# Separate transposed-input buffer for the first graph-attention chunk, overlapped with the tail of the second attention layer

A Trainium2 kernel in raw Bass, reviewed for correctness before it was run.

## The reference

~~~python
import numpy as np
import jax
import jax.numpy as jnp
def _softmax(x, axis=-1):
    return jax.nn.softmax(x, axis=axis)
def _gelu(x):
    return jax.nn.gelu(x, approximate=True)
def _silu(x):
    return jax.nn.silu(x)
def _sigmoid(x):
    return jax.nn.sigmoid(x)
def _layernorm(x, axis=-1, eps=1e-05):
    m = jnp.mean(x, axis=axis, keepdims=True)
    v = jnp.var(x, axis=axis, keepdims=True)
    return (x - m) / jnp.sqrt(v + eps)
def _scatter_add(tgt, idx, src, axis=0):
    return tgt.at[idx].add(src)
def _segment_sum(src, seg, n):
    return jax.ops.segment_sum(src, seg, n)
kernel_name = 'mk_adj_preln_d4_adj_r2_3ebd68'
def setup_inputs(seed: int=0):
    np.random.seed(seed)
    _w = jnp.asarray
    def _rec_inputs():
        import jax
        import jax.numpy as jnp
        _gk = jax.random.key(seed)
        x = -0.0002928 + 1 * jax.random.normal(jax.random.fold_in(_gk, 1), (128, 64, 256), jnp.float32)
        _a = jax.random.bernoulli(jax.random.fold_in(_gk, 2), 0.0625, (64, 64))
        _a = jnp.logical_or(_a, jnp.swapaxes(_a, -1, -2))
        _a = jnp.logical_or(_a, jnp.eye(64, dtype=bool))
        _af = _a.astype(jnp.float32)
        adj = _af
        return (x, adj)
    x, adj = _rec_inputs()
    def _L0_gnn_setup():
        import jax, jax.numpy as jnp
        import numpy as np
        B, N, D, H = (4, 1024, 256, 8)
        HD = D // H
        key = jax.random.key(seed)
        ks = jax.random.split(key, 10)
        x = jax.random.normal(ks[0], (B, N, D), dtype=jnp.float32)
        adj = (jax.random.uniform(ks[1], (N, N)) < 0.1).astype(jnp.float32)
        s = 1.0 / np.sqrt(D)
        Wq = jax.random.normal(ks[2], (D, D), dtype=jnp.float32) * s
        Wk = jax.random.normal(ks[3], (D, D), dtype=jnp.float32) * s
        Wv = jax.random.normal(ks[4], (D, D), dtype=jnp.float32) * s
        Wo = jax.random.normal(ks[5], (D, D), dtype=jnp.float32) * s
        bq = jnp.zeros((D,), jnp.float32)
        bk = jnp.zeros((D,), jnp.float32)
        bv = jnp.zeros((D,), jnp.float32)
        bo = jnp.zeros((D,), jnp.float32)
        return {'x': x, 'adj': adj, 'Wq': Wq, 'bq': bq, 'Wk': Wk, 'bk': bk, 'Wv': Wv, 'bv': bv, 'Wo': Wo, 'bo': bo}
    _L0_gnn_all = _L0_gnn_setup()
    _L0_gnn_in = {k: v for k, v in _L0_gnn_all.items() if k in ('Wq', 'bq', 'Wk', 'bk', 'Wv', 'bv', 'Wo', 'bo')}
    del _L0_gnn_all
    def _L1_gnn_setup():
        import jax, jax.numpy as jnp
        import numpy as np
        B, N, D, H = (16, 1025, 256, 8)
        LN_EPS = 1e-05
        def _make_mask(key, n):
            n_proto = n - 1
            adj = jax.random.bernoulli(key, 0.03, (n_proto, n_proto)).astype(jnp.float32)
            adj = jnp.clip(adj + adj.T + jnp.eye(n_proto, dtype=jnp.float32), 0.0, 1.0)
            mask = jnp.zeros((n, n), dtype=jnp.float32)
            mask = mask.at[0, :].set(1.0).at[:, 0].set(1.0)
            mask = mask.at[1:, 1:].set(adj)
            return mask
        key = jax.random.key(seed)
        ks = jax.random.split(key, 7)
        s = 1.0 / np.sqrt(D)
        return {'x': jax.random.normal(ks[0], (B, N, D), dtype=jnp.float32), 'w_qkv': jax.random.uniform(ks[1], (D, 3 * D), dtype=jnp.float32, minval=-s, maxval=s), 'w_proj': jax.random.uniform(ks[2], (D, D), dtype=jnp.float32, minval=-s, maxval=s), 'b_proj': jnp.zeros((D,), dtype=jnp.float32), 'ln_gamma': jnp.ones((D,), dtype=jnp.float32), 'ln_beta': jnp.zeros((D,), dtype=jnp.float32), 'attn_mask': _make_mask(ks[3], N)}
    _L1_gnn_all = _L1_gnn_setup()
    _L1_gnn_in = {k: v for k, v in _L1_gnn_all.items() if k in ('w_qkv', 'w_proj', 'b_proj', 'ln_gamma', 'ln_beta')}
    del _L1_gnn_all
    def _L2_gnn_setup():
        import jax, jax.numpy as jnp
        import numpy as np
        ALPHA = 0.2
        key = jax.random.key(seed)
        k0, k1, k2, k3 = jax.random.split(key, 4)
        B, N, C, F = (64, 512, 256, 256)
        x = jax.random.normal(k0, (B, N, C), dtype=jnp.float32)
        W = jax.random.normal(k1, (C, F), dtype=jnp.float32) * (1.414 / np.sqrt(C + F))
        a = jax.random.normal(k2, (2 * F, 1), dtype=jnp.float32) * (1.414 / np.sqrt(2 * F + 1))
        beta = jnp.ones((1,), dtype=jnp.float32)
        mask = (jax.random.uniform(k3, (N, N)) < 0.3).astype(jnp.float32)
        return {'x': x, 'W': W, 'a': a, 'beta': beta, 'mask': mask}
    _L2_gnn_all = _L2_gnn_setup()
    _L2_gnn_in = {k: v for k, v in _L2_gnn_all.items() if k in ('W', 'a', 'beta')}
    del _L2_gnn_all
    def _L3_gnn_setup():
        import jax, jax.numpy as jnp
        import numpy as np
        B, N, D, T = (64, 128, 256, 3)
        def _lin(v, W, b):
            return jnp.einsum('...i,oi->...o', v, W) + b
        key = jax.random.key(seed)
        ks = jax.random.split(key, 12)
        s2 = 1.0 / np.sqrt(2 * D)
        s1 = 1.0 / np.sqrt(D)
        return {'x': jax.random.normal(ks[0], (B, N, D), jnp.float32), 'in_mat': jax.random.uniform(ks[1], (N, N), jnp.float32) / N, 'out_mat': jax.random.uniform(ks[2], (N, N), jnp.float32) / N, 'w3_w': jax.random.normal(ks[3], (D, 2 * D), jnp.float32) * s2, 'w3_b': jnp.zeros((D,), jnp.float32), 'u3_w': jax.random.normal(ks[4], (D, D), jnp.float32) * s1, 'u3_b': jnp.zeros((D,), jnp.float32), 'w4_w': jax.random.normal(ks[5], (D, 2 * D), jnp.float32) * s2, 'w4_b': jnp.zeros((D,), jnp.float32), 'w5_w': jax.random.normal(ks[6], (D, 2 * D), jnp.float32) * s2, 'w5_b': jnp.zeros((D,), jnp.float32), 'u5_w': jax.random.normal(ks[7], (D, D), jnp.float32) * s1, 'u5_b': jnp.zeros((D,), jnp.float32)}
    _L3_gnn_all = _L3_gnn_setup()
    _L3_gnn_in = {k: v for k, v in _L3_gnn_all.items() if k in ('w3_w', 'w3_b', 'u3_w', 'u3_b', 'w4_w', 'w4_b', 'w5_w', 'w5_b', 'u5_w', 'u5_b')}
    del _L3_gnn_all
    return {'x': x, 'adj': adj, 'L0_gnn_Wq': _L0_gnn_in['Wq'], 'L0_gnn_bq': _L0_gnn_in['bq'], 'L0_gnn_Wk': _L0_gnn_in['Wk'], 'L0_gnn_bk': _L0_gnn_in['bk'], 'L0_gnn_Wv': _L0_gnn_in['Wv'], 'L0_gnn_bv': _L0_gnn_in['bv'], 'L0_gnn_Wo': _L0_gnn_in['Wo'], 'L0_gnn_bo': _L0_gnn_in['bo'], 'L1_gnn_w_qkv': _L1_gnn_in['w_qkv'], 'L1_gnn_w_proj': _L1_gnn_in['w_proj'], 'L1_gnn_b_proj': _L1_gnn_in['b_proj'], 'L1_gnn_ln_gamma': _L1_gnn_in['ln_gamma'], 'L1_gnn_ln_beta': _L1_gnn_in['ln_beta'], 'L2_gnn_W': _L2_gnn_in['W'], 'L2_gnn_a': _L2_gnn_in['a'], 'L2_gnn_beta': _L2_gnn_in['beta'], 'L3_gnn_w3_w': _L3_gnn_in['w3_w'], 'L3_gnn_w3_b': _L3_gnn_in['w3_b'], 'L3_gnn_u3_w': _L3_gnn_in['u3_w'], 'L3_gnn_u3_b': _L3_gnn_in['u3_b'], 'L3_gnn_w4_w': _L3_gnn_in['w4_w'], 'L3_gnn_w4_b': _L3_gnn_in['w4_b'], 'L3_gnn_w5_w': _L3_gnn_in['w5_w'], 'L3_gnn_w5_b': _L3_gnn_in['w5_b'], 'L3_gnn_u5_w': _L3_gnn_in['u5_w'], 'L3_gnn_u5_b': _L3_gnn_in['u5_b']}
def reference(x, adj, L0_gnn_Wq, L0_gnn_bq, L0_gnn_Wk, L0_gnn_bk, L0_gnn_Wv, L0_gnn_bv, L0_gnn_Wo, L0_gnn_bo, L1_gnn_w_qkv, L1_gnn_w_proj, L1_gnn_b_proj, L1_gnn_ln_gamma, L1_gnn_ln_beta, L2_gnn_W, L2_gnn_a, L2_gnn_beta, L3_gnn_w3_w, L3_gnn_w3_b, L3_gnn_u3_w, L3_gnn_u3_b, L3_gnn_w4_w, L3_gnn_w4_b, L3_gnn_w5_w, L3_gnn_w5_b, L3_gnn_u5_w, L3_gnn_u5_b):
    import jax
    import jax.numpy as jnp
    def _L0_gnn_ref(x, adj, Wq, bq, Wk, bk, Wv, bv, Wo, bo):
        import jax, jax.numpy as jnp
        import numpy as np
        B, N, D, H = (4, 1024, 256, 8)
        HD = D // H
        b, n, d = x.shape
        q = (x @ Wq + bq).reshape(b, n, H, HD)
        k = (x @ Wk + bk).reshape(b, n, H, HD)
        v = (x @ Wv + bv).reshape(b, n, H, HD)
        scores = jnp.einsum('bqhd,bkhd->bhqk', q, k) / jnp.sqrt(jnp.float32(HD))
        scores = scores + (1.0 - adj)[None, None, :, :] * -1000000000.0
        attn = jax.nn.softmax(scores, axis=-1)
        out = jnp.einsum('bhqk,bkhd->bqhd', attn, v).reshape(b, n, d)
        return out @ Wo + bo
    def _L1_gnn_ref(x, w_qkv, w_proj, b_proj, ln_gamma, ln_beta, attn_mask):
        import jax, jax.numpy as jnp
        import numpy as np
        B, N, D, H = (16, 1025, 256, 8)
        LN_EPS = 1e-05
        def _make_mask(key, n):
            n_proto = n - 1
            adj = jax.random.bernoulli(key, 0.03, (n_proto, n_proto)).astype(jnp.float32)
            adj = jnp.clip(adj + adj.T + jnp.eye(n_proto, dtype=jnp.float32), 0.0, 1.0)
            mask = jnp.zeros((n, n), dtype=jnp.float32)
            mask = mask.at[0, :].set(1.0).at[:, 0].set(1.0)
            mask = mask.at[1:, 1:].set(adj)
            return mask
        b, n, d = x.shape
        hd = d // H
        scale = hd ** (-0.5)
        qkv = (x @ w_qkv).reshape(b, n, 3, H, hd).transpose(2, 0, 3, 1, 4)
        q, k, v = (qkv[0], qkv[1], qkv[2])
        attn = jnp.einsum('bhnd,bhmd->bhnm', q, k) * scale
        attn = jnp.where(attn_mask[None, None] == 0, -jnp.inf, attn)
        attn = jax.nn.softmax(attn, axis=-1)
        o = jnp.einsum('bhnm,bhmd->bhnd', attn, v).transpose(0, 2, 1, 3).reshape(b, n, d)
        o = o @ w_proj + b_proj
        mu = jnp.mean(o, axis=-1, keepdims=True)
        var = jnp.mean(jnp.square(o - mu), axis=-1, keepdims=True)
        ln = (o - mu) * jax.lax.rsqrt(var + LN_EPS) * ln_gamma + ln_beta
        return o + ln
    def _L2_gnn_ref(x, W, a, beta, mask):
        import jax, jax.numpy as jnp
        import numpy as np
        ALPHA = 0.2
        F_ = W.shape[1]
        h = jnp.einsum('bnc,cf->bnf', x, W)
        a1, a2 = (a[:F_, 0], a[F_:, 0])
        s1 = jnp.einsum('bnf,f->bn', h, a1)
        s2 = jnp.einsum('bnf,f->bn', h, a2)
        e = jax.nn.leaky_relu(s1[:, :, None] + s2[:, None, :], negative_slope=ALPHA)
        e = e * mask[None, :, :]
        att = jax.nn.softmax(e, axis=2)
        h_prime = jnp.einsum('bij,bjf->bif', att, h)
        return jax.nn.elu(h_prime + beta * h)
    def _L3_gnn_ref(x, in_mat, out_mat, w3_w, w3_b, u3_w, u3_b, w4_w, w4_b, w5_w, w5_b, u5_w, u5_b):
        import jax, jax.numpy as jnp
        import numpy as np
        B, N, D, T = (64, 128, 256, 3)
        def _lin(v, W, b):
            return jnp.einsum('...i,oi->...o', v, W) + b
        h = x
        for _ in range(T):
            a_in = jnp.einsum('nm,bmd->bnd', in_mat, h)
            a_out = jnp.einsum('nm,bmd->bnd', out_mat, h)
            av = jnp.concatenate([a_in, a_out], axis=-1)
            z = jax.nn.sigmoid(_lin(av, w3_w, w3_b) + _lin(h, u3_w, u3_b))
            r = jax.nn.sigmoid(_lin(av, w4_w, w4_b) + _lin(h, u3_w, u3_b))
            hv = jnp.tanh(_lin(av, w5_w, w5_b) + _lin(r * h, u5_w, u5_b))
            h = (1.0 - z) * h + z * hv
        return h
    h = jnp.maximum(_layernorm(x, axis=-1), 0.0)
    x = x + _L0_gnn_ref(h, adj, L0_gnn_Wq, L0_gnn_bq, L0_gnn_Wk, L0_gnn_bk, L0_gnn_Wv, L0_gnn_bv, L0_gnn_Wo, L0_gnn_bo)
    h = jnp.maximum(_layernorm(x, axis=-1), 0.0)
    x = x + _L1_gnn_ref(h, L1_gnn_w_qkv, L1_gnn_w_proj, L1_gnn_b_proj, L1_gnn_ln_gamma, L1_gnn_ln_beta, adj)
    h = jnp.maximum(_layernorm(x, axis=-1), 0.0)
    x = x + _L2_gnn_ref(h, L2_gnn_W, L2_gnn_a, L2_gnn_beta, adj)
    h = jnp.maximum(_layernorm(x, axis=-1), 0.0)
    x = x + _L3_gnn_ref(h, adj, adj, L3_gnn_w3_w, L3_gnn_w3_b, L3_gnn_u3_w, L3_gnn_u3_b, L3_gnn_w4_w, L3_gnn_w4_b, L3_gnn_w5_w, L3_gnn_w5_b, L3_gnn_u5_w, L3_gnn_u5_b)
    return x
_drawn_inputs = setup_inputs
def setup_inputs(seed=0):
    import zlib
    import numpy as np
    out = dict(_drawn_inputs(seed))
    spreads = {'L0_gnn_bq': (0.0, 0.778),
     'L0_gnn_bk': (0.0, 0.8),
     'L0_gnn_bv': (0.0, 0.1),
     'L0_gnn_bo': (0.0, 0.1),
     'L1_gnn_b_proj': (0.0, 0.1),
     'L1_gnn_ln_gamma': (1.0, 0.2),
     'L1_gnn_ln_beta': (0.0, 0.1),
     'L3_gnn_w3_b': (0.0, 0.356),
     'L3_gnn_u3_b': (0.0, 0.447),
     'L3_gnn_w4_b': (0.0, 0.8),
     'L3_gnn_w5_b': (0.0, 0.278),
     'L3_gnn_u5_b': (0.0, 0.1)}
    factors = {'L2_gnn_a': 7.924}
    for name, (base, spread) in spreads.items():
        noise = np.random.default_rng([zlib.crc32(name.encode()), seed]).standard_normal(out[name].shape)
        drawn = base * np.exp(spread * noise) if base else spread * noise
        out[name] = jnp.asarray(drawn.astype(out[name].dtype))
    for name, factor in factors.items():
        out[name] = (out[name] * factor).astype(out[name].dtype)
    return out
~~~

## The kernel before

This version failed with a data race:

~~~text
RaceCondition: Single-core race (core 0)
WRITE(g_hT_hi_150) without proper synchronization with prior op READ(hT_hi_108) which is PE instruction #6863, but this WRITE is only synchronized with PE instructions through #6850.
Prior Instruction I-10206 :  PE Matmult out=[dt.float32@ring_set+1536:[[2048, 128], [1, 512]]] in=[dt.float32r@hT_hi_108_set:[[1024, 128], [1, 512]], dt.float32r@w1q_lo_84_set+128:[[512, 128], [1, 128]]] start_tensor_calc=False stop_tensor_calc=False tile_size=(128, 128) tile_position=(0, 0) 
Current Instruction I-2090 : ACT Activation wait:S[g_xT_ready]>=1 out=[dt.float32r@g_hT_hi_150_set:[[1024, 128], [1, 512]]] in=[dt.float32@scores_set:[[2048, 128], [1, 512]], 0, 1, 0] func=ActivationFunctionType.Copy  update:S[g_hT_hi_ready]++1
~~~

Parts that the change does not touch are left out, as marked.

~~~python
import concourse.bass as bass
from concourse import mybir
from contextlib import ExitStack
import numpy as np
F32 = mybir.dt.float32
F32R = mybir.dt.float32r
ALU = mybir.AluOpType
ACT = mybir.ActivationFunctionType
AX = mybir.AxisListType
B, N, D = 128, 64, 256
HEADS = 8
HD = D // HEADS
P = 128
EPS = 1e-5
ALPHA = 0.2
TILES = B * N // P
CT = 4
CW = CT * P
CHUNKS = TILES // CT
FT = D // P
BANK = 512
STEPS = 3
MASKED = -3e38
# ... lines 24 to 30 left out
class Phase(ExitStack):
# ... lines 32 to 35 left out
    def semaphore(self, nc, name):
        self.handles.append(nc.alloc_semaphore(name))
# ... lines 38 to 55 left out
class Parts:
    def __init__(self, plan, name, shape, at=None):
        size = -(-4 * int(np.prod(shape[1:])) // 32) * 32
        self.hi = plan.put(name + "_hi", shape, F32R, at)
        self.lo = plan.put(name + "_lo", shape, F32R, None if at is None else at + size)
def product(pe, out, stationary, moving, begins=True, ends=True):
    terms = []
    for s, m in zip(stationary, moving):
# ... lines 64 to 67 left out
    return last
def pair(parts, *index):
    return parts.hi[index], parts.lo[index]
def spread_rows(ap, times):
# ... lines 72 to 74 left out
def network(nc, x, ident, psum, layers, a, out):
    scores, ring = psum
    high = scores
    R = P // HD
    T = 2 * CHUNKS
    SCALE = float(np.float32(1.0) / np.sqrt(np.float32(HD)))
    GROUPS = CHUNKS // 2
    HALVES = 2 * STEPS
    WX = D + 2
    with Phase(nc) as ctx:
# ... lines 85 to 87 left out
        def sem(name):
            return ctx.semaphore(nc, name)
# ... lines 90 to 95 left out
        mask0 = sb("mask0", [P, N])
        own1 = {n: Parts(plan, f"w1{n}", [P, FT, D]) for n in names}
        parts = [own0, own1]
        adj2 = sb("adj2", [P, N])
# ... lines 100 to 114 left out
        hn = sb("hn", [P, CT, D])
        hT = Parts(plan, "hT", [P, FT, CW])
        qT = sb("qT", [P, FT, CW])
        kT = sb("kT", [P, FT, CW])
        v = sb("v", [P, 2, CT, D])
        s = sb("s", [P, 2, R, CT, 2, N])
# ... lines 121 to 123 left out
        pT = sb("pT", [P, R, CT, P])
        oT = Parts(plan, "oT", [P, FT, CW])
        o = sb("o", [P, 2, CT, D])
        o_n = sb("o_n", [P, 2, CT, D])
# ... lines 128 to 131 left out
        g_beta = sb("g_beta", [P, 1])
        start = plan.starts
        mats = ["w3", "w4", "w5", "u3", "u5"]
        wT = {m: Parts(plan, f"{m}T", [P, FT, D], start[f"w0{n}_hi"]) for m, n in zip(mats, names)}
        wT["u5"] = Parts(plan, "u5T", [P, FT, D], start["stage"])
        wa_terms = sb("wa_terms", [P, FT, 2 * D], F32, start["stage"] + 4096)
        g_w = Parts(plan, "g_w", [P, FT, WX], start["stage"] + 4096)
        wa2 = Parts(plan, "wa2", [P, FT, P], start["stage"] + 8256)
        u_stage = w_stage[:, 0, :, :]
        y_neg = w_stage[:, 0, :, :].rearrange("p o (c d) -> p (o c) d", d=D)
        tok = w_stage[:, 1, :, :].rearrange("p o (c d) -> p (o c) d", d=D)
        z = w_stage[:, 2, :, :]
        at_w1 = start["w1q_hi"]
        hw = sb("hw", [P, CT, WX], F32, at_w1)
        e = sb("e", [P, CT, N], F32, at_w1 + 4128)
        e_lrelu = sb("e_lrelu", [P, CT, N], F32, at_w1 + 5152)
        att = sb("att", [P, CT, 2, N], F32, at_w1 + 6176)
        attT = sb("attT", [P, CT, P], F32, at_w1 + 8224)
        beta_ident = sb("beta_ident", [P, P], F32, at_w1 + 10272)
        adjT = sb("adjT", [P, P], F32, at_w1 + 10784)
        g_hn = sb("g_hn", [P, CT, D], F32, start["hn"])
        g_hT = Parts(plan, "g_hT", [P, FT, CW], start["hT_hi"])
        h0 = [sb("h0_a", [P, FT, CW], F32, start["qT"]), sb("h0_b", [P, FT, CW], F32, start["kT"])]
        r_hn = [sb(f"r_hn_{q}", [P, CT, D], F32, start["s"] + 4096 * n) for n, q in enumerate("ab")]
        hw_next = sb("hw_next", [P, CT, WX], F32, start["s"] + 8192)
        hu = sb("hu", [P, FT, CW], F32, start["s"] + 8192)
        r = sb("r", [P, FT, CW], F32, start["s"] + 12288)
        hp = [Parts(plan, "hp_a", [P, FT, CW], start["v"]), Parts(plan, "hp_b", [P, FT, CW], start["oT_hi"])]
        agg = Parts(plan, "agg", [P, FT, CW], start["pT"])
        rhp = Parts(plan, "rhp", [P, FT, CW], start["o"])
        h = [sb("h_a", [P, FT, CW], F32, start["w1o_hi"]), sb("h_b", [P, FT, CW], F32, start["o_n"])]
        hv = sb("hv", [P, FT, CW], F32, start["beta_less_one"])
        class Norm:
            def __init__(self, tag, at):
                self.stats = sb(f"{tag}_stats", [P, CT, 6], F32, at)
                self.mean_var = sb(f"{tag}_mean_var", [P, CT, 2], F32, at + 96)
                self.var_eps = sb(f"{tag}_var_eps", [P, CT], F32, at + 128)
                self.minus_mean = sb(f"{tag}_minus_mean", [P, CT], F32, at + 160)
# ... lines 170 to 228 left out
        X_CUTS = [0, 1, 3, CHUNKS]
# ... lines 230 to 374 left out
        with nc.Block() as block:
            @block.sync
            def _(sp):
# ... lines 378 to 381 left out
                for dst, src in small:
                    sp.dma_start(dst, src).then_inc(small_loaded, 16)
                sp.dma_start(stage[:, 3, :, :], w0["wo"]).then_inc(w_loaded[3], 16)
                for n in (1, 2):
# ... lines 386 to 410 left out
                with sp.Fori(0, CHUNKS) as c:
                    sp.wait_ge(left, c * 2 + 2)
                    sp.dma_start(dst[:, bass.ds(c * CT, CT), :], x[:, bass.ds(c * CT, CT), :]).then_inc(stored, 16)
                sp.wait_ge(stored, 16 * CHUNKS)
            @block.gpsimd
# ... lines 416 to 557 left out
            def _(act):
# ... lines 559 to 566 left out
                def split_high(c):
                    for f in range(FT):
                        act.wait_ge(xT_ready, c * FT + f + 1)
                        act.activation(hT.hi[:, f, :], ring[:, f, :], ACT.Copy).then_inc(hT_hi_ready, 1)
                def copy_projection(c, n, dst, lay):
                    for m in range(FT):
                        act.wait_ge(qk_ready, c * 2 * FT + n * FT + m + 1)
                        bank = ring[:, (2 + m) if n == 0 else m, :]
                        if layer_of(c, lay) == 0:
                            ins = act.activation(dst[:, m, :], bank, ACT.Identity, bias=col_bias[:, n, m:m + 1])
                        else:
                            ins = act.activation(dst[:, m, :], bank, ACT.Copy)
                        ins.then_inc(qk_copied, 1)
                def exponential(i, par, r):
                    act.wait_ge(s_shifted, i * R + r + 1)
                    act.activation(s[:, par, r, :, :, :], s[:, par, r, :, :, :], ACT.Exp).then_inc(p_exp, 1)
                def copy_v(c, vpar):
                    for g in range(2):
                        act.wait_ge(v_ready, c * 2 + g + 1)
                        act.activation(v[:, vpar, 2 * g:2 * g + 2, :],
                                       ring[:, 2 + g, :].rearrange("p (t c) -> p t c", t=2),
                                       ACT.Copy).then_inc(v_copied, 1)
                def copy_pT(i):
                    for r in range(R):
                        act.wait_ge(pT_ready, (i - 1) * R + r + 1)
                        act.activation(pT[:, r, :, :].rearrange("p t q -> p (t q)"), ring[:, r, :],
                                       ACT.Copy).then_inc(pT_copied, 1)
                def o_normalise(i, par, lay):
                    if in_second(i - 3, lay):
# ... lines 596 to 605 left out
                def o_high(c):
                    for g in range(2):
                        act.wait_ge(oT_ready, c * 2 + g + 1)
                        act.activation(
                            oT.hi[:].rearrange("p m (t g q) -> p g t m q", t=CT, g=2)[:, g],
                            ring[:, g, :].rearrange("p (t m q) -> p t m q", t=CT, m=FT),
                            ACT.Copy).then_inc(oT_hi_ready, 1)
                def weight_high(n):
                    act.wait_ge(wT_ready, n + 1)
                    if mats[n] == "u5":
                        act.wait_ge(w_lo_ready, 2 * len(names))
                    act.activation(wT[mats[n]].hi[:], prep_bank(n).rearrange("p (k o) -> p k o", k=FT), ACT.Copy,
                                   scale=0.5 if mats[n] == "u5" else 1.0).then_inc(wT_hi_ready, 1)
                def body(i, par, lay):
                    if exists(i - 1):
                        copy_pT(i)
                    if exists(i + 1):
                        split_high(i + 1)
                    if isinstance(i, int) and i == T - 2:
                        graph_normalise(0, 0)
                    o_normalise(i, par, lay)
                    if exists(i):
                        for r in range(R - 1):
                            exponential(i, par, r)
                    if exists(i - 1):
                        o_high(i - 1)
                    if exists(i):
                        exponential(i, par, R - 1)
                    if isinstance(i, int):
                        if i == T - 2:
                            graph_high(0, high)
                        if i == CHUNKS - 1:
                            weight_high(0)
                            weight_high(1)
                            act.wait_ge(wa_steps, 2)
                            act.activation(g_w.hi[:], w_ext[:], ACT.Copy).then_inc(gw_hi_ready, 1)
                        if i == CHUNKS:
                            weight_high(2)
                        if i == CHUNKS + 1:
                            act.wait_ge(x_biased, CHUNKS)
                            act.activation(wa2.hi[:], w_ext[:, :, D + 1:D + 2].to_broadcast([P, FT, P]), ACT.Copy)\
                                .then_inc(gw_hi_ready, 1)
                        if i == CHUNKS + 2:
                            weight_high(3)
                            weight_high(4)
                    if isinstance(i, int) and i == -1:
# ... lines 652 to 662 left out
                    if isinstance(i, int) and i == -1:
                        act.wait_ge(w_loaded[3], 16)
                        act.activation(parts[0]["o"].hi[:], stage[:, 3, :, :], ACT.Copy).then_inc(w_hi_ready, 1)
                        act.activation(bv_rows[:], col_bias[:, 2, :].unsqueeze(2).to_broadcast([P, FT, P]), ACT.Copy)\
                            .then_inc(bv_spread, 1)
                    if isinstance(i, int) and i == CHUNKS - 3:
                        act.wait_ge(w1_loaded, 16 * len(names))
                        for n in range(len(names)):
                            act.activation(parts[1][names[n]].hi[:], stage[:, n, :, :], ACT.Copy)\
                                .then_inc(w_hi_ready, 1)
                def norm_rows(ln, dst, c, q, read=None):
                    if not isinstance(c, int):
                        act.wait_ge(ln.ready, 1)
                    act.wait_ge(ln.ready, c + 1)
                    if read is not None:
                        wait(act, *read)
                    for t in range(CT):
                        last = act.activation(dst[:, t:t + 1, :], rows_of(c, t, 1), ACT.Relu,
                                              bias=ln.shift_by[:, q, t:t + 1], scale=ln.rstd[:, q, t:t + 1])
                    last.then_inc(ln.hn_ready, 1)
                def graph_normalise(c, q):
                    norm_rows(gn, g_hn, c, q, (g_xT_ready, c * FT))
                def graph_high(c, psum=ring, bank=0):
                    for f in range(FT):
                        act.wait_ge(g_xT_ready, c * FT + f + 1)
                        act.activation(g_hT.hi[:, f, :], psum[:, bank + f, :], ACT.Copy).then_inc(g_hT_hi_ready, 1)
                def copy_hw(c, t, psum=ring, bank=2, dst=hw):
                    act.wait_ge(hw_ready, c * CT + t + 1)
                    act.activation(dst[:, t, :], psum[:, bank + t % 2, 0:WX], ACT.Copy).then_inc(hw_copied, 1)
                def g_exponential(c):
                    act.wait_ge(e_shifted, c + 1)
                    act.activation(e[:], e[:], ACT.Exp).then_inc(e_exp, 1)
                def graph_out(c, psum=ring, bank=2):
                    wait(act, g_x_done, c)
                    for g in range(2):
                        act.wait_ge(y_ready, c * 2 + g + 1)
                        act.activation(y_neg[:, 2 * g:2 * g + 2, :], psum[:, bank + g, :].rearrange("p (t c) -> p t c", t=2),
                                       ACT.Relu, scale=-1.0).then_inc(y_read, 1)
                    act.wait_ge(y_read, c * 2 + 2)
                    act.activation(y_neg[:], y_neg[:], ACT.Exp, scale=-1.0).then_inc(y_exp_ready, 1)
                def enter(c, me, psum=ring, bank=2):
                    for f in range(FT):
                        act.wait_ge(r_xT_ready, c * FT + f + 1)
                        act.activation(hp[me].hi[:, f, :], psum[:, bank + f, :], ACT.Copy)
                        act.activation(h0[me][:, f, :], psum[:, bank + f, :], ACT.Copy).then_inc(h0_hi_ready, 1)
                def half(s):
                    n = s.n
                    if s.step > 0:
                        for q in range(2):
                            act.wait_ge(tok_ready, (s.later - 2) * 2 + q + 1)
                            act.activation(tok[:, 2 * q:2 * q + 2, :],
                                           ring[:, q, :].rearrange("p (t d) -> p t d", t=2), ACT.Copy)\
                                .then_inc(tok_copied, 1)
                    if not s.first:
# ... lines 717 to 720 left out
                    if not s.last:
                        act.wait_ge(hu_ready, n * FT + 1)
                        act.activation(hu[:, 0, :], ring[:, 2, :], ACT.Copy).then_inc(hu_copied, 1)
                    if not s.first:
                        act.wait_ge(rh_done, n)
                        if isinstance(n, int) and n == 1:
                            act.wait_ge(x_plus_o, 16 * CHUNKS)
                            act.wait_ge(x_plus_beta, 16 * CHUNKS)
                        act.activation(rhp.hi[:], r[:], ACT.Copy).then_inc(rh_hi_ready, 1)
                    if s.graph_b is not None:
                        g_exponential(s.graph_b)
                    if not s.last:
                        act.wait_ge(hu_ready, (n + 1) * FT)
                        act.activation(hu[:, 1, :], ring[:, 3, :], ACT.Copy).then_inc(hu_copied, 1)
                    if s.graph_a is not None:
                        graph_high(s.graph_a)
                    if not s.last:
                        for m in range(FT):
                            act.wait_ge(agg_ready, n * FT + m + 1)
                            act.activation(agg.hi[:, m, :], high[:, m, :], ACT.Copy).then_inc(agg_hi_ready, 1)
                    if not s.first:
                        for m in range(FT):
# ... lines 743 to 780 left out
                for n in range(3):
                    if n == 1:
                        normalise(-2, 0, 0)
                    act.wait_ge(w_loaded[n], 16)
                    act.activation(parts[0][names[n]].hi[:], stage[:, n, :, :], ACT.Copy).then_inc(w_hi_ready, 1)
                iterations(act, body)
                copy_pT(T - 1)
# ... lines 788 to 808 left out
            def _(dve):
# ... lines 810 to 892 left out
                def weight_low(n):
                    dve.wait_ge(wT_hi_ready, n + 1)
                    bank = prep_bank(n).rearrange("p (k o) -> p k o", k=FT)
                    dve.scalar_tensor_tensor(wT[mats[n]].lo[:], bank, 0.5 if mats[n] == "u5" else 1.0,
                                             f32(wT[mats[n]].hi[:]), ALU.mult, ALU.subtract).then_inc(wT_lo_ready, 1)
                def later_weights(i):
                    if i == CHUNKS - 2:
# ... lines 900 to 911 left out
                    if i == CHUNKS - 1:
                        weight_low(0)
                        weight_low(1)
                        dve.wait_ge(gw_hi_ready, 1)
                        dve.tensor_tensor(g_w.lo[:], w_ext[:], f32(g_w.hi[:]), ALU.subtract).then_inc(gw_lo_ready, 1)
                    if i == CHUNKS:
                        weight_low(2)
# ... lines 919 to 925 left out
                    if i == CHUNKS + 1:
                        dve.wait_ge(gw_hi_ready, 2)
                        dve.tensor_tensor(wa2.lo[:], w_ext[:, :, D + 1:D + 2].to_broadcast([P, FT, P]), f32(wa2.hi[:]),
                                          ALU.subtract).then_inc(gw_lo_ready, 1)
                    if i == CHUNKS + 2:
                        weight_low(3)
                        weight_low(4)
                def body(i, par, lay):
# ... lines 934 to 940 left out
                    if exists(i + 1):
                        for f in range(FT):
                            dve.wait_ge(hT_hi_ready, (i + 1) * FT + f + 1)
                            dve.tensor_tensor(hT.lo[:, f, :], ring[:, f, :], f32(hT.hi[:, f, :]),
                                              ALU.subtract).then_inc(hT_lo_ready, 1)
                    if exists(i):
                        mask_and_max(i, par, 2, lay)
                    if exists(i - 2):
                        take_first(i, par, lay)
                    if exists(i):
                        mask_and_max(i, par, 3, lay)
                    if exists(i - 2):
                        take_out(i - 2, 1, par, lay)
                    if exists(i - 1):
                        o_low(i - 1)
                    if exists(i):
                        for r in range(R):
                            sums(i, par, r)
                    if isinstance(i, int):
                        later_weights(i)
                    if isinstance(i, int) and i == T - 2:
                        graph_low(0, high)
                    o_stats(i, par, lay)
                    final_sum(i, par, lay)
                    if isinstance(i, int) and i == T - 2:
                        rows_stats(gn, 1, x_final)
                    if isinstance(i, int) and i == 0:
                        dve.wait_ge(bias_product, 1)
                        dve.tensor_tensor(out_bias[0][:], out_bias[0][:], scores[:, 0, 0:D], ALU.add)\
                            .then_inc(bias_ready, 1)
                    if isinstance(i, int) and i == CHUNKS - 3:
                        split_low(1, range(len(names)))
                    if isinstance(i, int) and i == -1:
                        dve.wait_ge(small_loaded, 16 * len(small))
                        dve.tensor_scalar(mask_step[:], adj2[:], -1.0, 1.0, ALU.mult, ALU.add).then_inc(mask_steps, 1)
                        dve.tensor_scalar(masks[1][:], adj2[:], 0.0, MASKED, ALU.is_equal, ALU.mult)\
                            .then_inc(mask_steps, 1)
# ... lines 978 to 984 left out
                    if not isinstance(c, int):
                        dve.wait_ge(ln.ready, 1)
                    wait(dve, ln.ready, c)
                    if written is not None:
                        dve.wait_ge(written, c + 1)
                    for t in range(CT):
                        last = dve.bn_stats(ln.stats[:, t, :], rows_of(c, t, 1))
                    last.then_inc(ln.bn_done, 1)
                    dve.wait_ge(ln.bn_done, c + 1)
                    dve.memset(carrier[:], 0.0)
                    for t in range(CT):
                        last = dve.bn_aggr(ln.mean_var[:, t, :], ln.stats[:, t, :])
                    last.then_inc(ln.stats_ready, 1)
                def recurrence_stats(c):
                    rows_stats(rn, c, g_x_done)
                def graph_low(c, psum=ring, bank=0):
                    for f in range(FT):
                        dve.wait_ge(g_hT_hi_ready, c * FT + f + 1)
                        dve.tensor_tensor(g_hT.lo[:, f, :], psum[:, bank + f, :], f32(g_hT.hi[:, f, :]),
                                          ALU.subtract).then_inc(g_hT_lo_ready, 1)
                def graph_scores(c, psum=ring, bank=2, src=hw):
                    dve.wait_ge(s2_ready, c + 1)
                    dve.wait_ge(hw_copied, (c + 1) * CT)
                    for g in range(2):
                        rows = slice(g * N, (g + 1) * N)
                        s2 = psum[rows, bank, :].rearrange("p (t g j) -> p t g j", g=2, j=N)[:, :, g, :]
                        last = dve.tensor_tensor(e[rows, :, :], s2,
                                                 src[rows, :, D:D + 1].to_broadcast([N, CT, N]), ALU.add)
                    last.then_inc(e_sum, 1)
                    dve.wait_ge(e_sum, c + 1)
                    dve.scalar_tensor_tensor(e_lrelu[:], e[:], ALPHA, e[:], ALU.mult, ALU.max).then_inc(e_leaky, 1)
                    dve.wait_ge(e_leaky, c + 1)
                    dve.tensor_tensor(e[:], e_lrelu[:], adj2[:].unsqueeze(1).to_broadcast([P, CT, N]), ALU.mult)\
                        .then_inc(e_masked, 1)
                    dve.wait_ge(e_masked, c + 1)
                    dve.reduce_max(g_mx[:], e[:], AX.X).then_inc(e_max, 1)
                def graph_attention(c):
# ... lines 1022 to 1027 left out
                    for g in range(2):
                        rows = slice(g * N, (g + 1) * N)
                        last = dve.tensor_tensor(att[rows, :, g, :], e[rows, :, :],
                                                 g_rtotal[rows, :].unsqueeze(2).to_broadcast([N, CT, N]), ALU.mult)
                    last.then_inc(att_ready, 1)
                def copy_attT(c, psum=ring, bank=2):
# ... lines 1034 to 1048 left out
                def enter(c, me, psum=ring, bank=2):
                    for f in range(FT):
                        dve.wait_ge(h0_hi_ready, c * FT + f + 1)
                        dve.tensor_tensor(hp[me].lo[:, f, :], psum[:, bank + f, :], f32(hp[me].hi[:, f, :]),
                                          ALU.subtract).then_inc(h0_lo_ready, 1)
                def leave(c):
# ... lines 1055 to 1070 left out
                def half(s):
                    n = s.n
                    if not s.first:
                        dve.wait_ge(r_done, n * FT)
                        dve.scalar_tensor_tensor(r[:], r[:], 1.0, s.h_before()[:], ALU.add, ALU.mult).then_inc(rh_done, 1)
                        dve.wait_ge(rh_hi_ready, n)
                        dve.tensor_tensor(rhp.lo[:], r[:], f32(rhp.hi[:]), ALU.subtract).then_inc(rh_lo_ready, 1)
                    if s.graph_b is not None:
                        graph_attention(s.graph_b)
# ... lines 1080 to 1109 left out
                    if not s.first and s.before_step < STEPS - 1:
                        for m in range(FT):
                            dve.wait_ge(h_hi_ready, (s.later - 1) * FT + m + 1)
                            dve.tensor_tensor(hp[s.other].lo[:, m, :], h[s.other][:, m, :],
                                              f32(hp[s.other].hi[:, m, :]), ALU.subtract).then_inc(h_lo_ready, 1)
                    if not s.last:
                        for m in range(FT):
# ... lines 1117 to 1173 left out
            def _(pe):
# ... lines 1175 to 1283 left out
                def body(i, par, lay):
# ... lines 1285 to 1296 left out
                    if exists(i + 1):
                        c = i + 1
                        own = parts[layer_of(c, lay)]
                        for n, name in enumerate(("q", "k")):
# ... lines 1301 to 1306 left out
                            for m in range(FT):
                                if n == 0 and exists(i - 2):
                                    pe.wait_ge(x_done, (i - 2) * 2 + m + 1)
                                elif n == 0 and exists(i):
                                    pe.wait_ge(v_copied, i * 2 + m + 1)
                                if n == 1 and exists(i - 1):
                                    pe.wait_ge(oT_lo_ready, (i - 1) * 2 + m + 1)
                                product(pe, ring[:, (2 + m) if n == 0 else m, :], columns(own[name], m), hT_moving)\
                                    .then_inc(qk_ready, 1)
                        if isinstance(i, int) and i == -1:
                            pe.wait_ge(w_lo_ready, 3)
                        if isinstance(i, int) and i == T - 2:
                            pe.wait_ge(g_hT_lo_ready, FT)
                            pe.wait_ge(gw_lo_ready, 2)
                            for t in range(CT):
                                wait(pe, hw_copied, t - 1)
                                graph_product(0, t, high, 2)
                        for g in range(2):
                            pe.wait_ge(qk_copied, c * 2 * FT + g + 1)
                            rows_product(hT, own["v"], 2 + g, g, v_ready)
                    if isinstance(i, int) and i == 0:
                        pe.wait_ge(w_loaded[3], 16)
                        pe.wait_ge(bv_spread, 1)
                        wait(pe, s_masked, R)
                        for k in range(FT):
                            last = pe.matmul(scores[:, 0, 0:D], bv_rows[:, k, :], stage[:, 3, k, :],
                                             start=(k == 0), stop=(k == FT - 1))
                        last.then_inc(bias_product, 1)
                def moving(parts_):
                    return [pair(parts_, slice(None), k, slice(None)) for k in range(FT)]
                def transposes(rows, psum, bank, signal):
                    for f in range(FT):
                        for t in range(CT):
                            last = pe.transpose(psum[:, bank + f, t * P:(t + 1) * P], rows[:, t, f * P:(f + 1) * P],
                                                ident[:])
                        last.then_inc(signal, 1)
                def graph_rows(c, psum=ring, bank=0):
                    pe.wait_ge(gn.hn_ready, c + 1)
                    transposes(g_hn, psum, bank, g_xT_ready)
                def graph_product(c, t, psum=ring, bank=2):
                    stat = [pair(g_hT, slice(None), k, slice(t * P, (t + 1) * P)) for k in range(FT)]
                    product(pe, psum[:, bank + t % 2, 0:WX], stat, moving(g_w)).then_inc(hw_ready, 1)
                def graph_s2(c, psum=ring, bank=2):
                    pe.wait_ge(hw_copied, c * CT + 3)
                    product(pe, psum[:, bank, :], moving(wa2), moving(g_hT)).then_inc(s2_ready, 1)
                def graph_attT(c, psum=ring, bank=2):
                    pe.wait_ge(att_ready, c + 1)
                    for t in range(CT):
                        last = pe.transpose(psum[:, bank, t * P:(t + 1) * P],
                                            att[:, t, :, :].rearrange("p g j -> p (g j)"), ident[:])
                    last.then_inc(attT_ready, 1)
                def graph_aggregate(c, psum=ring, bank=2, src=hw):
                    pe.wait_ge(attT_copied, c + 1)
                    for g in range(2):
                        for t in (2 * g, 2 * g + 1):
                            last = pe.matmul(psum[:, bank + g, (t % 2) * D:(t % 2 + 1) * D], attT[:, t, :],
                                             src[:, t, 0:D], start=True, stop=True)
                        last.then_inc(y_ready, 1)
                def enter(c, q, psum=ring, bank=2):
                    pe.wait_ge(rn.hn_ready, c + 1)
                    transposes(r_hn[q], psum, bank, r_xT_ready)
                def half(s):
                    n = s.n
                    if not s.last:
# ... lines 1371 to 1396 left out
                        for m in range(FT):
                            product(pe, ring[:, 2 + m, :], columns(wT["u3"], m), moving(hp[s.me])).then_inc(hu_ready, 1)
                        if s.step > 0:
                            pe.wait_ge(tok_copied, (s.later - 1) * 2)
# ... lines 1401 to 1406 left out
                        if s.first:
                            pe.wait_ge(adj_loaded, 32)
                        rows = r_hn[s.me] if s.step == 0 else tok
                        for m in range(FT):
                            for t in range(CT):
                                last = pe.matmul(high[:, m, t * P:(t + 1) * P], rows[:, t, m * P:(m + 1) * P],
                                                 adjT[:], start=True, stop=True)
                            last.then_inc(agg_ready, 1)
# ... lines 1415 to 1425 left out
                    if s.graph_a is not None:
                        pe.wait_ge(g_hT_lo_ready, (s.graph_a + 1) * FT)
                        graph_product(s.graph_a, 0)
                        graph_product(s.graph_a, 1)
                    if s.graph_b is not None:
                        graph_attT(s.graph_b)
                    if not s.last:
# ... lines 1433 to 1435 left out
                        for m in range(FT):
                            product(pe, ring[:, m, :], columns(wT["w4"], m), moving(agg)).then_inc(r_ready, 1)
                    if s.graph_a is not None:
                        for t in (2, 3):
                            pe.wait_ge(hw_copied, s.graph_a * CT + t - 1)
                            graph_product(s.graph_a, t)
                    if s.graph_b is not None:
                        graph_aggregate(s.graph_b)
                    if s.first:
                        graph_aggregate(1, high, 2, hw_next)
                    if not s.last:
                        for m in range(FT):
                            product(pe, high[:, m, :], columns(wT["w3"], m), moving(agg)).then_inc(z_ready, 1)
                    if s.graph_a is not None:
                        graph_s2(s.graph_a)
                    if s.leaves is not None:
                        pe.wait_ge(h_done, n * FT)
# ... lines 1453 to 1464 left out
                            last.then_inc(final_ready, 1)
                    if not s.last:
                        if not s.first:
                            pe.wait_ge(hv_done, n * FT)
                        if s.first:
                            pe.wait_ge(x_plus_pos, 4)
                        for m in range(FT):
                            product(pe, high[:, 2 + m, :], columns(wT["w5"], m), moving(agg), ends=False)
                    if s.first:
                        pe.wait_ge(hu_copied, FT)
                        enter(1, 1)
                iterations(pe, body)
                scores_piece(T - 1)
                p_transposes(T - 1, 1)
                pe.wait_ge(s_masked, (T - 1) * R + 1)
                graph_s2(0, high, 0)
                o_products(T - 1, 1)
                values(T - 1, 1)
                graph_attT(0, high, 0)
                pe.wait_ge(s_masked, T * R)
                graph_rows(1, high, 2)
                graph_aggregate(0, high, 0)
                p_transposes(T, 0)
                pe.wait_ge(g_hT_lo_ready, 2 * FT)
                for t in range(CT):
                    if t >= 2:
                        pe.wait_ge(hw_copied, CT + t - 1)
                    graph_product(1, t, high, 2)
                o_products(T, 1)
                graph_s2(1, high, 2)
                values(T, 0)
                o_products(T + 1, 1)
# ... lines 1497 to 1499 left out
def build(nc, a, out):
    with ExitStack() as ctx:
        x = ctx.enter_context(nc.sbuf_tensor("x", [P, TILES, D], F32))
        ident = ctx.enter_context(nc.sbuf_tensor("ident", [P, P], F32))
        scores = ctx.enter_context(nc.psum_tensor("scores", [P, 4, BANK], F32))
        ring = ctx.enter_context(nc.psum_tensor("ring", [P, 4, BANK], F32))
        ident_steps = ctx.enter_context(nc.semaphore("ident_steps"))
        ctx.enter_context(nc.allow_non_contiguous_dma(reason="small transposed and replicated loads"))
        with nc.Block() as block:
            @block.gpsimd
            def _(pool):
# ... lines 1511 to 1514 left out
                pool.wait_ge(ident_steps, 2)
        def rows(ap):
            return ap.rearrange("(k p) n -> p k n", p=P)
        adj = a["adj"]
        wqkv = rows(a["L1_gnn_w_qkv"])
        first = dict(adj=adj, wq=rows(a["L0_gnn_Wq"]), wk=rows(a["L0_gnn_Wk"]), wv=rows(a["L0_gnn_Wv"]),
                     wo=rows(a["L0_gnn_Wo"]), bq=a["L0_gnn_bq"], bk=a["L0_gnn_bk"], bv=a["L0_gnn_bv"],
                     bo=a["L0_gnn_bo"])
        second = dict(wq=wqkv[:, :, 0:D], wk=wqkv[:, :, D:2 * D], wv=wqkv[:, :, 2 * D:3 * D],
                      wo=rows(a["L1_gnn_w_proj"]), bo=a["L1_gnn_b_proj"], gamma=a["L1_gnn_ln_gamma"],
                      beta=a["L1_gnn_ln_beta"])
        network(nc, x, ident, (scores, ring), (first, second), a, out)
INPUTS = ["x", "adj", "L0_gnn_Wq", "L0_gnn_bq", "L0_gnn_Wk", "L0_gnn_bk", "L0_gnn_Wv", "L0_gnn_bv",
# ... lines 1528 to 1531 left out
def kernel(**inputs):
# ... lines 1533 to 1538 left out
    for name in INPUTS:
        v = np.ascontiguousarray(inputs[name])
        arrays[f"in_{name}"] = v
        handles[name] = nc.dram_tensor(f"in_{name}", v.shape, mb.dt.from_np(v.dtype), kind="ExternalInput").ap()
    out = nc.dram_tensor("out_x", (B, N, D), mb.dt.float32, kind="ExternalOutput").ap()
# ... lines 1544 to 1547 left out
~~~

## The change

The graph-attention layer starts its first chunk while the second attention layer is still projecting its last chunk. The transposed, hi/lo-split input of that first chunk gets its own storage, `g_hT_first`, in the space of the later-weights staging area. It therefore no longer shares bytes with `hT`, which the projections are still reading. The producing and consuming helpers take the buffer as a parameter, and all later chunks keep using `g_hT`.

~~~diff
--- before.py
+++ after.py
@@ -150,8 +150,9 @@
         beta_ident = sb("beta_ident", [P, P], F32, at_w1 + 10272)
         adjT = sb("adjT", [P, P], F32, at_w1 + 10784)
         g_hn = sb("g_hn", [P, CT, D], F32, start["hn"])
         g_hT = Parts(plan, "g_hT", [P, FT, CW], start["hT_hi"])
+        g_hT_first = Parts(plan, "g_hT_first", [P, FT, CW], start["later_w"] + 4096)
         h0 = [sb("h0_a", [P, FT, CW], F32, start["qT"]), sb("h0_b", [P, FT, CW], F32, start["kT"])]
         r_hn = [sb(f"r_hn_{q}", [P, CT, D], F32, start["s"] + 4096 * n) for n, q in enumerate("ab")]
         hw_next = sb("hw_next", [P, CT, WX], F32, start["s"] + 8192)
         hu = sb("hu", [P, FT, CW], F32, start["s"] + 8192)
@@ -632,9 +633,9 @@
                     if exists(i):
                         exponential(i, par, R - 1)
                     if isinstance(i, int):
                         if i == T - 2:
-                            graph_high(0, high)
+                            graph_high(0, high, 0, g_hT_first)
                         if i == CHUNKS - 1:
                             weight_high(0)
                             weight_high(1)
                             act.wait_ge(wa_steps, 2)
@@ -681,12 +682,12 @@
                                               bias=ln.shift_by[:, q, t:t + 1], scale=ln.rstd[:, q, t:t + 1])
                     last.then_inc(ln.hn_ready, 1)
                 def graph_normalise(c, q):
                     norm_rows(gn, g_hn, c, q, (g_xT_ready, c * FT))
-                def graph_high(c, psum=ring, bank=0):
+                def graph_high(c, psum=ring, bank=0, dst=g_hT):
                     for f in range(FT):
                         act.wait_ge(g_xT_ready, c * FT + f + 1)
-                        act.activation(g_hT.hi[:, f, :], psum[:, bank + f, :], ACT.Copy).then_inc(g_hT_hi_ready, 1)
+                        act.activation(dst.hi[:, f, :], psum[:, bank + f, :], ACT.Copy).then_inc(g_hT_hi_ready, 1)
                 def copy_hw(c, t, psum=ring, bank=2, dst=hw):
                     act.wait_ge(hw_ready, c * CT + t + 1)
                     act.activation(dst[:, t, :], psum[:, bank + t % 2, 0:WX], ACT.Copy).then_inc(hw_copied, 1)
                 def g_exponential(c):
@@ -958,9 +959,9 @@
                             sums(i, par, r)
                     if isinstance(i, int):
                         later_weights(i)
                     if isinstance(i, int) and i == T - 2:
-                        graph_low(0, high)
+                        graph_low(0, high, 0, g_hT_first)
                     o_stats(i, par, lay)
                     final_sum(i, par, lay)
                     if isinstance(i, int) and i == T - 2:
                         rows_stats(gn, 1, x_final)
@@ -996,12 +997,12 @@
                         last = dve.bn_aggr(ln.mean_var[:, t, :], ln.stats[:, t, :])
                     last.then_inc(ln.stats_ready, 1)
                 def recurrence_stats(c):
                     rows_stats(rn, c, g_x_done)
-                def graph_low(c, psum=ring, bank=0):
+                def graph_low(c, psum=ring, bank=0, dst=g_hT):
                     for f in range(FT):
                         dve.wait_ge(g_hT_hi_ready, c * FT + f + 1)
-                        dve.tensor_tensor(g_hT.lo[:, f, :], psum[:, bank + f, :], f32(g_hT.hi[:, f, :]),
+                        dve.tensor_tensor(dst.lo[:, f, :], psum[:, bank + f, :], f32(dst.hi[:, f, :]),
                                           ALU.subtract).then_inc(g_hT_lo_ready, 1)
                 def graph_scores(c, psum=ring, bank=2, src=hw):
                     dve.wait_ge(s2_ready, c + 1)
                     dve.wait_ge(hw_copied, (c + 1) * CT)
@@ -1319,9 +1320,9 @@
                             pe.wait_ge(g_hT_lo_ready, FT)
                             pe.wait_ge(gw_lo_ready, 2)
                             for t in range(CT):
                                 wait(pe, hw_copied, t - 1)
-                                graph_product(0, t, high, 2)
+                                graph_product(0, t, high, 2, g_hT_first)
                         for g in range(2):
                             pe.wait_ge(qk_copied, c * 2 * FT + g + 1)
                             rows_product(hT, own["v"], 2 + g, g, v_ready)
                     if isinstance(i, int) and i == 0:
@@ -1342,14 +1343,14 @@
                         last.then_inc(signal, 1)
                 def graph_rows(c, psum=ring, bank=0):
                     pe.wait_ge(gn.hn_ready, c + 1)
                     transposes(g_hn, psum, bank, g_xT_ready)
-                def graph_product(c, t, psum=ring, bank=2):
-                    stat = [pair(g_hT, slice(None), k, slice(t * P, (t + 1) * P)) for k in range(FT)]
+                def graph_product(c, t, psum=ring, bank=2, rows=g_hT):
+                    stat = [pair(rows, slice(None), k, slice(t * P, (t + 1) * P)) for k in range(FT)]
                     product(pe, psum[:, bank + t % 2, 0:WX], stat, moving(g_w)).then_inc(hw_ready, 1)
-                def graph_s2(c, psum=ring, bank=2):
+                def graph_s2(c, psum=ring, bank=2, rows=g_hT):
                     pe.wait_ge(hw_copied, c * CT + 3)
-                    product(pe, psum[:, bank, :], moving(wa2), moving(g_hT)).then_inc(s2_ready, 1)
+                    product(pe, psum[:, bank, :], moving(wa2), moving(rows)).then_inc(s2_ready, 1)
                 def graph_attT(c, psum=ring, bank=2):
                     pe.wait_ge(att_ready, c + 1)
                     for t in range(CT):
                         last = pe.transpose(psum[:, bank, t * P:(t + 1) * P],
@@ -1476,9 +1477,9 @@
                 iterations(pe, body)
                 scores_piece(T - 1)
                 p_transposes(T - 1, 1)
                 pe.wait_ge(s_masked, (T - 1) * R + 1)
-                graph_s2(0, high, 0)
+                graph_s2(0, high, 0, g_hT_first)
                 o_products(T - 1, 1)
                 values(T - 1, 1)
                 graph_attT(0, high, 0)
                 pe.wait_ge(s_masked, T * R)
~~~

## The check

The check is the build for the chip, then a run in the instruction-level simulator with its race detector on. The run must end, and the outputs must be finite and agree with the reference within bounds. The ways it can end:

A. it passes
B. a data race: two accesses to the same memory (SBUF, PSUM or DRAM) that nothing orders, a PSUM bank conflict among them
C. a semaphore race: a wait that different increments can meet, or an increment or clear that is not ordered with a wait and can change what the wait sees
D. deadlock or hang: instructions wait on each other for ever, whether the build finds the cycle, the simulator stops, or the run times out
E. NaN or inf turns up in an output or on the way
F. wrong values: finite, but they differ from the reference by more than the check allows
G. a read of memory that was never written or still holds another tile's data, or an access out of bounds
H. the build refuses the kernel: no space, an operand or instruction that the hardware rules do not allow, or a check of the builder such as low-precision accumulation
I. the chip stops the program with an error

## The review, before the run

**The reported race.** In body T-2 (CHUNKS = 16, T = 32, so i = 30), PE issues the first chunk's transposes and then the q, k and v projections of chunk 31, which read `hT`. ACT's `graph_high(0, high)` waited only for `g_xT_ready`, so PE was ordered only up to the transposes (#6850). PE matmul #6863 was still reading `hT_hi`. Moving the destination off `hT` removes this conflict.

**Were all uses moved?** Chunk 0 is written by `graph_high(0, high, 0, g_hT_first)` and `graph_low(0, high, 0, g_hT_first)`. It is read by `graph_product(0, t, high, 2, g_hT_first)` and `graph_s2(0, high, 0, g_hT_first)`. No other visible chunk-0 use of `g_hT` remains. Defaults are bound to `g_hT`, which is defined earlier, so chunks 1 onward are unchanged.

**Chunk 1 into `g_hT`.** It waits for `g_xT_ready` >= 3, which comes from `graph_rows(1, high, 2)`. That call follows every projection of chunk 31 in PE program order, so the `hT` readers are finished. DVE's reads of `hT.hi` precede `hT_lo_ready`, on which those projections depend. Safe.

**The new region.** Each part is 4 × 2 × 512 = 4096 bytes. With `start["later_w"] + 4096`, hi falls on the second 4096-byte slot and lo on the third. If `later_w` is the allocation behind `w_stage`, these are the slots of `tok` and `z`, and earlier of staged w4 and w5.
- Earlier readers: PE's transposes of w4 and w5. ACT has passed `act.wait_ge(wT_ready, n + 1)` for n = 1 and 2 by i = 16. DVE follows through `wT_hi_ready`. Both are 14 iterations before the new writes.
- Later writers: ACT copies `tok` after `tok_ready`. `z` should follow `z_ready`. PE raises both after `graph_s2(0, …)` in program order.
- `y_neg` and `u_stage` are the first slot, which is untouched.
- `g_w` and `wa2` lie off `stage`. They must already coexist with `tok` and `z` during the recurrence, so they should not overlap the new buffer.

**Counts.** No increment or wait changed. Chunk 0 gives two increments each of `g_hT_hi_ready` and `g_hT_lo_ready`, and PE waits for FT = 2. Chunk 1 waits for 2 × FT.

**PSUM around it.**
- Banks 2 and 3 of `scores`: DVE runs `mask_and_max(i, par, 2/3)` before `graph_low`, so `g_hT_lo_ready` also frees them for `graph_product(0, …)`.
- Banks 0 and 1: `graph_low` has read them before PE moves on.
- `graph_s2(0, high, 0)` writes bank 0 after `s_masked` >= (T-1)·R+1.
- `graph_rows(1, high, 2)` waits for T·R.
- `graph_product(1, t)` waits for `hw_copied` >= 5 and then 6. `graph_s2(1)` waits for 7, so bank 2 has been read.

**Other aliases.** `hw` is 4128 bytes over w1q plus 32 bytes of w1k. It is written after `hw_ready`, which follows the q and k projections. `att` reaches 32 bytes into w1v, but its visible DVE writes come after `s2_ready`, past the v products. `hw_next` lies in the second half of `s`, and PE issues `p_transposes(T, 0)` before `graph_product(1, …)`.

**Deadlock.** PE's `wait(pe, hw_copied, t - 1)` in body T-2 needs ACT to copy hw before `copy_v`. The visible order allows this, but the call itself is in left-out lines.

**Numerics.** The hi/lo split and the products are the same; only the address changed.

**Least trusted place.** `scores_piece(T - 1)` overwrites banks 2 and 3, where chunk 0's last hw products stand. The shown PE waits cover only `hw_copied` >= 2 before it. Its own waits are in left-out lines. The earlier run stopped before this point, so a second unordered pair there would be new. Any early zeroing of `att` is equally hidden.

A 0.62, B 0.22, C 0.02, D 0.05, E 0.01, F 0.04, G 0.02, H 0.02, I 0.00

Forecast: A

## The result

The version read memory that it had not written, or went out of bounds.

~~~text
RuntimeError: Attempt to read data for sbuf tensor hw_next_158 (id: 96) accessed memory that's potentially conflicting with
  - hu_159 (line 55, 
~~~

## The repair

A later version passed the same check. Against the failing version:

~~~diff
--- before.py
+++ after.py
@@ -148,19 +148,19 @@
         att = sb("att", [P, CT, 2, N], F32, at_w1 + 6176)
         attT = sb("attT", [P, CT, P], F32, at_w1 + 8224)
         beta_ident = sb("beta_ident", [P, P], F32, at_w1 + 10272)
         adjT = sb("adjT", [P, P], F32, at_w1 + 10784)
         g_hn = sb("g_hn", [P, CT, D], F32, start["hn"])
         g_hT = Parts(plan, "g_hT", [P, FT, CW], start["hT_hi"])
         g_hT_first = Parts(plan, "g_hT_first", [P, FT, CW], start["later_w"] + 4096)
         h0 = [sb("h0_a", [P, FT, CW], F32, start["qT"]), sb("h0_b", [P, FT, CW], F32, start["kT"])]
         r_hn = [sb(f"r_hn_{q}", [P, CT, D], F32, start["s"] + 4096 * n) for n, q in enumerate("ab")]
-        hw_next = sb("hw_next", [P, CT, WX], F32, start["s"] + 8192)
+        hw_next = sb("hw_next", [P, CT, WX], F32, start["w_ext"])
         hu = sb("hu", [P, FT, CW], F32, start["s"] + 8192)
         r = sb("r", [P, FT, CW], F32, start["s"] + 12288)
         hp = [Parts(plan, "hp_a", [P, FT, CW], start["v"]), Parts(plan, "hp_b", [P, FT, CW], start["oT_hi"])]
         agg = Parts(plan, "agg", [P, FT, CW], start["pT"])
         rhp = Parts(plan, "rhp", [P, FT, CW], start["o"])
         h = [sb("h_a", [P, FT, CW], F32, start["w1o_hi"]), sb("h_b", [P, FT, CW], F32, start["o_n"])]
         hv = sb("hv", [P, FT, CW], F32, start["beta_less_one"])
         class Norm:
             def __init__(self, tag, at):
~~~

## Why

**The fault.** Two printed lines give the same start address to two tensors that are needed in the same stretch of code:

- `hw_next = sb("hw_next", [P, CT, WX], F32, start["s"] + 8192)`
- `hu = sb("hu", [P, FT, CW], F32, start["s"] + 8192)`

Per partition, `hw_next` is 4 × 258 × 4 = 4128 bytes and `hu` is 2 × 512 × 4 = 4096. They share all of `hu`. The last 32 bytes of `hw_next` also fall in `r`, which starts at `start["s"] + 12288`.

**The order of events.** `hw_next` holds the hw product of graph chunk 1. PE reads it in the first recurrence half: `if s.first:` then `graph_aggregate(1, high, 2, hw_next)`. In that half, with n = 0, the order is as follows.

1. PE issues the u3 products and raises `hu_ready`, early in `half`.
2. ACT waits `act.wait_ge(hu_ready, n * FT + 1)`, which is 1, and writes `hu[:, 0, :]`. It then waits for `(n + 1) * FT` = 2 and writes `hu[:, 1, :]`. Only after both does it write `agg.hi`.
3. PE runs the w4 products on `moving(agg)`. The waits just before them are left out, but a correctly ordered read of `agg` comes after both `hu` copies, since ACT issues them first.
4. PE reaches the `hw_next` call, later in its own program order.

By then the bytes hold `hu`. The four operands `src[:, t, 0:D]` cover bytes 0–1024, 1032–2056, 2064–3088 and 3096–4120. Each meets `hu`, and the last 24 bytes of the fourth lie in `r`. The tool stops on a read of `hw_next_158` from memory conflicting with `hu_159`. It is an overwrite before the last use, in an order the code itself enforces, so it shows up as a bad read and not as a race.

**The change under review did not create it.** Both lines stand unchanged in its diff context. The previous run reported the `hT` race instead. The new buffer `g_hT_first` removed that report, and the run then came to this overlap.

**The repair.** One line differs: `hw_next` moves to `start["w_ext"]`. The address of `w_ext` is not printed, but the passing run implies that `hu` and `r` no longer overwrite it, and that `graph_aggregate(1, high, 2, hw_next)` finds chunk 1's product. This is a cure, since the data now survives until its last read, and the later version passed the same check. The visible uses of `w_ext` are the splits into `g_w` and `wa2`, at i = CHUNKS - 1 and CHUNKS + 1, long before the tail that produces chunk 1.

**Not settled.** The message is cut off and does not name the reading instruction. The PE call is the visible reader of `hw_next`. `graph_scores` can read it through `src`, but that call is left out. `w_ext` is used with shape [P, FT, WX], 2064 bytes, so the new place runs 2064 bytes past it. What lies there is not printed, and only the passing run vouches for it.

## On a chip

It would do harm on a chip: by the code's own order PE would multiply chunk 1's attention by `hu` values and return finite wrong results with no error. The last few bytes lie in `r`, whose first write is in left-out lines, so what they would hold is not settled. This rests on the addresses and program order in the code; no chip run is shown.

## The review in hindsight

The review missed the fault and gave G 0.02. The step that went wrong is under "Other aliases": "`hw_next` lies in the second half of `s`, and PE issues `p_transposes(T, 0)` before `graph_product(1, …)`." It checked `hw_next` only against the old owner of the bytes, `s`, at the start of its life. It assumed that nothing else took those bytes before its last read.

The very next line declares `hu` at the same `start["s"] + 8192`. PE's `half` issues the `hu` products before `graph_aggregate(1, high, 2, hw_next)`. ACT's `half` copies `hu` before `agg.hi`, which PE needs first. Apart from the waits on `agg`, all of that is printed, and it sufficed to put G well above 0.02.

The sentence "No other visible chunk-0 use of `g_hT` remains" holds, and so does the finding that the `hT` conflict is gone. The place named as least trusted, `scores_piece(T - 1)`, was not what the tool reported. The later version passed with no change there.

## What to carry to other kernels

When buffers are placed by hand at fixed addresses, list every tensor on each address range and compare whole lifetimes: the last read of one against the first write of the next, not only the first write against the previous owner. Work out byte sizes too, since a row of D + 2 columns made `hw_next` 32 bytes longer than the slot that `hu` fills. When a change removes a reported race, review the code after that point as untested, because the next fault may lie in lines the change never touched. An overwrite whose order is enforced by semaphores is no race, so being synchronised does not show that the data is still there.
